# Attention phase: score production moved one tile ahead, with four score buffers and the two transpose-copy halves swapped between ScalarE and VectorE

A Trainium2 kernel in raw Bass, reviewed for correctness before it was run.

## The reference

~~~python
import numpy as np
import jax
import jax.numpy as jnp
def _softmax(x, axis=-1):
    return jax.nn.softmax(x, axis=axis)
def _gelu(x):
    return jax.nn.gelu(x, approximate=True)
def _silu(x):
    return jax.nn.silu(x)
def _sigmoid(x):
    return jax.nn.sigmoid(x)
def _layernorm(x, axis=-1, eps=1e-05):
    m = jnp.mean(x, axis=axis, keepdims=True)
    v = jnp.var(x, axis=axis, keepdims=True)
    return (x - m) / jnp.sqrt(v + eps)
def _scatter_add(tgt, idx, src, axis=0):
    return tgt.at[idx].add(src)
def _segment_sum(src, seg, n):
    return jax.ops.segment_sum(src, seg, n)
kernel_name = 'mk_seq_preln_d1_jaxref_r4_521079'
def setup_inputs(seed: int=0):
    np.random.seed(seed)
    _w = jnp.asarray
    def _L0_attn_setup():
        import jax, jax.numpy as jnp
        import numpy as np
        import math
        HIDDEN = 256
        HEADS = 16
        HEAD_DIM = HIDDEN // HEADS
        MAX_POS = 512
        BATCH = 2
        SEQ = 512
        key = jax.random.key(seed)
        ks = jax.random.split(key, 8)
        s = 0.02
        return {'hidden_states': jax.random.normal(ks[0], (BATCH, SEQ, HIDDEN), jnp.float32), 'Wq': jax.random.normal(ks[1], (HIDDEN, HIDDEN), jnp.float32) * s, 'bq': jnp.zeros((HIDDEN,), jnp.float32), 'Wk': jax.random.normal(ks[2], (HIDDEN, HIDDEN), jnp.float32) * s, 'bk': jnp.zeros((HIDDEN,), jnp.float32), 'Wv': jax.random.normal(ks[3], (HIDDEN, HIDDEN), jnp.float32) * s, 'bv': jnp.zeros((HIDDEN,), jnp.float32), 'dist_emb': jax.random.normal(ks[4], (2 * MAX_POS - 1, HEAD_DIM), jnp.float32) * s}
    _L0_attn_in = _L0_attn_setup()
    def _L0_ffn_setup():
        import jax, jax.numpy as jnp
        import numpy as np
        TOP_K = 2
        key = jax.random.key(seed)
        ks = jax.random.split(key, 7)
        B, L, D, H, E, S = (2, 512, 256, 128, 16, 512)
        s = lambda fan_in: (1.0 / np.sqrt(fan_in)).astype(np.float32)
        return {'x': jax.random.normal(ks[0], (B, L, D), jnp.float32), 'gate_w': jax.random.normal(ks[1], (E, D), jnp.float32) * s(D), 'w1': jax.random.normal(ks[2], (E, H, D), jnp.float32) * s(D), 'w2': jax.random.normal(ks[3], (E, D, H), jnp.float32) * s(H), 'sfc1': jax.random.normal(ks[4], (S, D), jnp.float32) * s(D), 'sfc2': jax.random.normal(ks[5], (S, D), jnp.float32) * s(D), 'sfc3': jax.random.normal(ks[6], (D, S), jnp.float32) * s(S)}
    _L0_ffn_in = _L0_ffn_setup()
    _d = {'L0_attn_hidden_states': _L0_attn_in['hidden_states'], 'L0_attn_Wq': _L0_attn_in['Wq'], 'L0_attn_bq': _L0_attn_in['bq'], 'L0_attn_Wk': _L0_attn_in['Wk'], 'L0_attn_bk': _L0_attn_in['bk'], 'L0_attn_Wv': _L0_attn_in['Wv'], 'L0_attn_bv': _L0_attn_in['bv'], 'L0_attn_dist_emb': _L0_attn_in['dist_emb'], 'L0_ffn_gate_w': _L0_ffn_in['gate_w'], 'L0_ffn_w1': _L0_ffn_in['w1'], 'L0_ffn_w2': _L0_ffn_in['w2'], 'L0_ffn_sfc1': _L0_ffn_in['sfc1'], 'L0_ffn_sfc2': _L0_ffn_in['sfc2'], 'L0_ffn_sfc3': _L0_ffn_in['sfc3']}
    _x0 = _d['L0_attn_hidden_states']
    _d['L0_attn_hidden_states'] = jax.random.normal(jax.random.fold_in(jax.random.key(seed), 1), (8, 1024, 256), dtype=_x0.dtype)
    del _x0
    return _d
def reference(L0_attn_hidden_states, L0_attn_Wq, L0_attn_bq, L0_attn_Wk, L0_attn_bk, L0_attn_Wv, L0_attn_bv, L0_attn_dist_emb, L0_ffn_gate_w, L0_ffn_w1, L0_ffn_w2, L0_ffn_sfc1, L0_ffn_sfc2, L0_ffn_sfc3):
    def _L0_attn_ref(hidden_states, Wq, bq, Wk, bk, Wv, bv, dist_emb):
        import jax, jax.numpy as jnp
        import numpy as np
        import math
        HIDDEN = 256
        HEADS = 16
        HEAD_DIM = HIDDEN // HEADS
        MAX_POS = 512
        BATCH = 2
        SEQ = 512
        B, S, H = hidden_states.shape
        q = (hidden_states @ Wq.T + bq).reshape(B, S, HEADS, HEAD_DIM)
        k = (hidden_states @ Wk.T + bk).reshape(B, S, HEADS, HEAD_DIM)
        v = (hidden_states @ Wv.T + bv).reshape(B, S, HEADS, HEAD_DIM)
        scores = jnp.einsum('bqhd,bkhd->bhqk', q, k) / math.sqrt(HEAD_DIM)
        pos_q = jnp.arange(S)
        distance = pos_q[:, None] - pos_q[None, :]
        pos_emb = dist_emb[MAX_POS - 1 + distance]
        scores = scores + jnp.einsum('bqhd,qkd->bhqk', q, pos_emb)
        scores = scores + jnp.einsum('bkhd,qkd->bhqk', k, pos_emb)
        probs = jax.nn.softmax(scores, axis=-1)
        ctx = jnp.einsum('bhqk,bkhd->bqhd', probs, v)
        return ctx.reshape(B, S, H)
    def _L0_ffn_ref(x, gate_w, w1, w2, sfc1, sfc2, sfc3):
        import jax, jax.numpy as jnp
        import numpy as np
        TOP_K = 2
        B, L, D = x.shape
        E = gate_w.shape[0]
        shared = jnp.einsum('bls,ds->bld', jax.nn.silu(jnp.einsum('bld,sd->bls', x, sfc1)) * jnp.einsum('bld,sd->bls', x, sfc2), sfc3)
        logits = jnp.einsum('bld,ed->ble', x, gate_w)
        top_w, top_idx = jax.lax.top_k(logits, TOP_K)
        top_w = jax.nn.softmax(top_w, axis=-1)
        xf = x.reshape(-1, D)
        T = xf.shape[0]
        idx = top_idx.reshape(T, TOP_K)
        wk = top_w.reshape(T, TOP_K)
        dispatch = jnp.zeros((T, E), xf.dtype).at[jnp.arange(T)[:, None], idx].add(wk)
        h = jax.nn.silu(jnp.einsum('td,ehd->teh', xf, w1))
        moe = jnp.einsum('teh,te,edh->td', h, dispatch, w2)
        return moe.reshape(B, L, D) + shared
    x = L0_attn_hidden_states
    x = x + _L0_attn_ref(_layernorm(x, axis=-1), L0_attn_Wq, L0_attn_bq, L0_attn_Wk, L0_attn_bk, L0_attn_Wv, L0_attn_bv, L0_attn_dist_emb)
    x = x + _L0_ffn_ref(_layernorm(x, axis=-1), L0_ffn_gate_w, L0_ffn_w1, L0_ffn_w2, L0_ffn_sfc1, L0_ffn_sfc2, L0_ffn_sfc3)
    return x
_drawn_inputs = setup_inputs
def setup_inputs(seed=0):
    import zlib
    import numpy as np
    out = dict(_drawn_inputs(seed))
    spreads = {'L0_attn_bq': (0.0, 0.8), 'L0_attn_bk': (0.0, 0.8), 'L0_attn_bv': (0.0, 0.1)}
    factors = {'L0_attn_Wq': 3.877, 'L0_attn_Wk': 3.768, 'L0_attn_dist_emb': 8.0}
    for name, (base, spread) in spreads.items():
        noise = np.random.default_rng([zlib.crc32(name.encode()), seed]).standard_normal(out[name].shape)
        drawn = base * np.exp(spread * noise) if base else spread * noise
        out[name] = jnp.asarray(drawn.astype(out[name].dtype))
    for name, factor in factors.items():
        out[name] = (out[name] * factor).astype(out[name].dtype)
    return out
~~~

## The kernel before

This version passed the check below.

Parts that the change does not touch are left out, as marked.

~~~python
from contextlib import ExitStack
import numpy as np
import concourse.bass as bass
from concourse import mybir
from concourse.alu_op_type import AluOpType as ALU
FP32 = mybir.dt.float32
BF16 = mybir.dt.bfloat16
U32 = mybir.dt.uint32
ACT = mybir.ActivationFunctionType
AXIS = mybir.AxisListType
P = 128
B, S, D = 8, 1024, 256
H, DH = 16, 16
BH = B * H
E, F = 16, 128
SH = 512
MAX_POS = 512
TABLE = 2 * S
EPS = 1e-5
DC = D // P
TOK = 512
TT = TOK // P
GROUPS = B * S // TOK
KT = S // P
PART_A = (0, 0, 1, 1, 0, 2)
PART_B = (0, 1, 0, 1, 2, 0)
ROWS = len(PART_A) * DH
HQ = 64
WIN = HQ + P - 1
def wait_count(engine, semaphore, count):
    if not (isinstance(count, int) and count <= 0):
        engine.wait_ge(semaphore, count)
def wait_apart(engine, semaphore, count, passed):
    wait_count(engine, semaphore, count)
    if not isinstance(count, int):
        engine.sem_inc(passed, 1)
def _bank_pair(ctx, nc, name):
    return ctx.enter_context(nc.psum_tensor(name, [P, 2, 512], FP32))
def project(nc, io, scratch):
    with ExitStack() as ctx:
        def sb(name, shape, dt=FP32):
            return ctx.enter_context(nc.sbuf_tensor(name, shape, dt))
        def sem(name):
            return ctx.enter_context(nc.semaphore(name))
# ... lines 45 to 62 left out
        psT = ctx.enter_context(nc.psum_tensor("p_psT", [P, DC, TOK], FP32))
        psQK = ctx.enter_context(nc.psum_tensor("psQK", [P, 4, TOK], FP32))
        psV = ctx.enter_context(nc.psum_tensor("psV", [P, TT, D], FP32))
# ... lines 66 to 75 left out
        STORES = 3 * len(PART_A) + 1
        with nc.Block() as block:
            @block.sync
            def _(sp):
# ... lines 80 to 100 left out
                def store(b, par):
# ... lines 102 to 106 left out
                    sp.wait_ge(part3, g + 1)
                    for rows, pattern, first in (("q_a", PART_A, 0), ("k_a", PART_A, 2), ("k_b", PART_B, 2)):
                        for i, part in enumerate(pattern):
                            dst = scratch[rows][i, bass.ds(b * H, H), :, par * TOK:(par + 1) * TOK]
                            sp.dma_start(dst.rearrange("(half h) d s -> (h d) half s", half=2),
                                         parts[:, par, part, first:first + 2, :]).then_inc(stored[par], 16)
                load_x(0, 0)
                load_x(0, 1)
# ... lines 115 to 138 left out
            def _(dve):
# ... lines 140 to 142 left out
                nc.vector.tensor_copy(table[:, 1, end:TABLE], table[:, 1, end - 1:end].to_broadcast([DH, TABLE - end])).then_inc(table_step, 1)
                first = S - MAX_POS
                nc.vector.tensor_copy(table[:, 0, 0:first], table[:, 0, first:first + 1].to_broadcast([DH, first])).then_inc(table_step, 1)
                nc.vector.memset(table[:, 0, TABLE - 1:TABLE], 0.0).then_inc(table_step, 1)
                dve.wait_ge(table_step, 3)
# ... lines 148 to 186 left out
            def _(pe):
                pe.wait_ge(weights_in, 7 * 16)
                with pe.Fori(0, B) as b:
                    for par in range(2):
# ... lines 191 to 198 left out
                        for slot in range(4):
                            w, half = (wq, wk)[slot // 2], slot % 2
                            for c in range(DC):
                                ins = nc.tensor.matmul(psQK[:, slot, :], w[:, c, half * P:(half + 1) * P], xT[:, par, c, :],
                                                       start=c == 0, stop=c == DC - 1)
                            ins.then_inc(qk_psum, 1)
# ... lines 205 to 210 left out
            @block.scalar
            def _(act):
                act.wait_ge(weights_in, 7 * 16)
                act.wait_ge(bias_set, 1)
                with act.Fori(0, B) as b:
                    for par in range(2):
                        g = b * 2 + par
                        act.wait_ge(xT_psum, g + 1)
                        nc.scalar.activation(xT[:, par], psT[:, :, :], ACT.Copy).then_inc(xT_ready, 1)
                        act.wait_ge(rest1, g)
                        for slot in range(4):
                            bias, scale = ((bias_q, 1.0), (bias_k4, -0.25))[slot // 2]
                            act.wait_ge(qk_psum, g * 4 + slot + 1)
                            nc.scalar.activation(qk32[:, slot * TOK:(slot + 1) * TOK], psQK[:, slot, :], ACT.Identity,
                                                 bias=bias[:, slot % 2:slot % 2 + 1], scale=scale).then_inc(qk32_ready, 1)
                        act.wait_ge(qk32_ready, g * 4 + 4)
                        act.wait_ge(stored[par], b * STORES * 16)
                        nc.scalar.activation(parts[:, par, 0].rearrange("p a t -> p (a t)"), qk32[:, :], ACT.Copy).then_inc(part1, 1)
def position(nc, scratch):
    PER_BLOCK = 4
    QQ = S // (HQ * PER_BLOCK)
    BLOCKS = QQ * KT
    STEPS = 8
    QS, KS = HQ // STEPS, P // STEPS
    PARTS = 4
    PQ = HQ // PARTS
    GROUPS6 = len(PART_A)
    with ExitStack() as ctx:
        def sb(name, shape, dt=FP32):
            return ctx.enter_context(nc.sbuf_tensor(name, shape, dt))
        def sem(name):
            return ctx.enter_context(nc.semaphore(name))
        queries = [sb(f"queries{h}", [ROWS, BH, HQ], BF16) for h in range(PER_BLOCK)]
        keys = sb("keys", [ROWS, BH, P], BF16)
        falling = [sb(f"falling{i}", [ROWS, WIN], BF16) for i in range(2)]
        rising = [sb(f"rising{i}", [ROWS, WIN], BF16) for i in range(2)]
# ... lines 247 to 256 left out
        with nc.Block() as block:
            @block.sync
            def _(sp):
                def load_queries(qq, h):
                    for g in range(GROUPS6):
                        first = (qq * PER_BLOCK + h) * HQ
                        sp.dma_start(queries[h][g * DH:(g + 1) * DH, :, :],
                                     scratch["q_a"][g, :, :, first:first + HQ].rearrange("h d s -> d h s")).then_inc(queries_in[h], 16)
                def load_keys(kt):
                    for g in range(GROUPS6):
# ... lines 267 to 271 left out
                def load_rising(qq, kt, h):
                    sp.dma_start(rising[h % 2][:, :], scratch["tables"][1, :, bass.ds((S - P + (qq * PER_BLOCK + h) * HQ) - kt * P, WIN)]
                                 ).then_inc(rising_in[h % 2], 16)
                def block_of(qq, kt, nxt, last=False):
                    for h in range(PER_BLOCK):
                        m = (kt + qq * KT) * PER_BLOCK + h
                        wait_apart(sp, q_terms, (m + 2) * STEPS, sp_passed)
                        load_falling(*((qq, kt) if h < 1 else nxt), (h + 3) % PER_BLOCK)
                        if h == PER_BLOCK - 1 and not last:
                            wait_apart(sp, k_terms, (m + 1) * STEPS, sp_passed)
                            load_keys(nxt[1])
                        wait_apart(sp, k_added, (m + 1) * STEPS, sp_passed)
                        for part in range(PARTS):
                            first = qq * PER_BLOCK * HQ + h * HQ + part * PQ
                            sp.dma_start(scratch["z"][first // (S // 2)][:, first % (S // 2):first % (S // 2) + PQ, bass.ds(kt * P, P)],
                                         z[h % 2][:, part * PQ:(part + 1) * PQ, :]).then_inc(z_out[h % 2][part], 16)
                        load_rising(*((qq, kt) if h < 2 else nxt), (h + 2) % PER_BLOCK)
# ... lines 289 to 300 left out
                for qq in range(QQ):
                    with sp.Fori(0, KT - 1) as kt:
                        block_of(qq, kt, (qq, kt + 1))
                    block_of(qq, KT - 1, (qq + 1, 0) if qq < QQ - 1 else (0, 0), last=qq == QQ - 1)
                for i in range(2):
                    for part in range(PARTS):
# ... lines 307 to 310 left out
            def _(pe):
                def query_terms(m, h, step):
                    wait_count(pe, q_copied, m * STEPS + step - 1)
                    for i in range(QS):
                        q = step * QS + i
                        ins = nc.tensor.matmul(q_ps[step % 2][:, i // 4, (i % 4) * P:(i % 4 + 1) * P], queries[h][:, :, q],
                                               falling[h % 2][:, HQ - 1 - q:HQ - 1 - q + P], start=True, stop=True)
                    ins.then_inc(q_terms, 1)
                def key_terms(m, h, step):
                    pe.wait_ge(k_added, m * STEPS + max(step - 1, 0))
                    for i in range(KS):
                        k = step * KS + i
                        ins = nc.tensor.matmul(k_ps[step % 2][:, i // 8, (i % 8) * HQ:(i % 8 + 1) * HQ], keys[:, :, k],
                                               rising[h % 2][:, P - 1 - k:P - 1 - k + HQ], start=True, stop=True)
                    ins.then_inc(k_terms, 1)
                pe.wait_ge(queries_in[0], GROUPS6 * 16)
                pe.wait_ge(falling_in[0], 16)
                for step in range(STEPS):
                    query_terms(0, 0, step)
                with pe.Fori(0, BLOCKS) as n:
                    pe.wait_ge(keys_in, (n + 1) * GROUPS6 * 16)
                    for h in range(PER_BLOCK):
                        m = n * PER_BLOCK + h
                        pe.wait_ge(rising_in[h % 2], (n * 2 + h // 2 + 1) * 16)
                        pe.wait_ge(falling_in[(h + 1) % 2], (n * 2 + (h + 1) // 2 + 1) * 16)
                        quarter = n // KT if h < PER_BLOCK - 1 else ((n + 1) % BLOCKS) // KT
                        pe.wait_ge(queries_in[(h + 1) % PER_BLOCK], (quarter + 1) * GROUPS6 * 16)
                        for step in range(STEPS):
                            query_terms(m + 1, (h + 1) % PER_BLOCK, step)
                            key_terms(m, h, step)
            @block.scalar
            def _(act):
                def copy(m, h, step):
                    act.wait_ge(q_terms, m * STEPS + step + 1)
                    nc.scalar.activation(z[h % 2][:, step * QS:(step + 1) * QS, :],
                                         q_ps[step % 2][:, :, :].rearrange("p a (q k) -> p (a q) k", k=P), ACT.Copy).then_inc(q_copied, 1)
                for step in range(STEPS):
                    copy(0, 0, step)
                with act.Fori(0, BLOCKS) as n:
                    for h in range(PER_BLOCK):
                        for step in range(STEPS):
                            if step % (STEPS // PARTS) == 0:
                                act.wait_ge(z_out[(h + 1) % 2][step // (STEPS // PARTS)], (n * 2 + (h + 1) // 2) * 16)
                            copy(n * PER_BLOCK + h + 1, (h + 1) % PER_BLOCK, step)
            @block.vector
            def _(dve):
                with dve.Fori(0, BLOCKS) as n:
                    for h in range(PER_BLOCK):
                        m = n * PER_BLOCK + h
                        dve.wait_ge(q_copied, (m + 1) * STEPS)
                        for step in range(STEPS):
                            dve.wait_ge(k_terms, m * STEPS + step + 1)
                            part = z[h % 2][:, :, step * KS:(step + 1) * KS].rearrange("p q k -> p k q")
                            nc.vector.tensor_tensor(part, k_ps[step % 2][:, :, :].rearrange("p a (k q) -> p (a k) q", q=HQ),
                                                    part, ALU.add).then_inc(k_added, 1)
def attend(nc, io, scratch, ctx_all):
    GT = 4
    VW = 32
    HALF = KT // 2
    ZSLOTS = 4
    with ExitStack() as ctx:
        def sb(name, shape, dt=FP32):
            return ctx.enter_context(nc.sbuf_tensor(name, shape, dt))
        def sem(name):
            return ctx.enter_context(nc.semaphore(name))
        ident = sb("a_ident", [P, P])
        q_rows = [sb(f"q_rows{i}", [ROWS, S], BF16) for i in range(2)]
        k_rows = [sb(f"k_rows{i}", [ROWS, S], BF16) for i in range(2)]
        z = [sb(f"a_z{i}", [P, S]) for i in range(ZSLOTS)]
        scores = [sb(f"scores{i}", [P, S]) for i in range(2)]
        minus_max = sb("minus_max", [P, GT])
        probs = [sb(f"probs{i}", [P, S]) for i in range(2)]
        probs_t = [sb(f"probs_t{i}", [P, KT, GT * P]) for i in range(2)]
        v_batch = sb("v_batch", [P, 2, KT, H, DH])
        v_head = [sb(f"v_head{i}", [P, KT, VW]) for i in range(2)]
        pv_sb = sb("pv_sb", [P, P])
        inv_sum = sb("inv_sum", [P, GT])
        qk_ps = [_bank_pair(ctx, nc, f"qk_ps{i}") for i in range(2)]
        pt_ps = [ctx.enter_context(nc.psum_tensor(f"pt_ps{i}", [P, HALF, P], FP32)) for i in range(2)]
        pv_ps = ctx.enter_context(nc.psum_tensor("pv_ps", [P, 512], FP32))
        back_ps = ctx.enter_context(nc.psum_tensor("back_ps", [P, 512], FP32))
        ident_in, v_in, v_head_ready, v_head_set = sem("ident_in"), sem("v_in"), sem("v_head_ready"), sem("v_head_set")
        rows_in = [sem(f"rows_in{i}") for i in range(2)]
        z_in = [sem(f"z_in{i}") for i in range(ZSLOTS)]
        dve_passed, pool_passed = sem("a_dve_passed"), sem("a_pool_passed")
        qk_done, scores_ready, exp_done = sem("qk_done"), sem("scores_ready"), sem("exp_done")
        transposed = [sem(f"transposed{i}") for i in range(2)]
        copied = [sem(f"copied{i}") for i in range(2)]
        pv_done, pv_copied, back_done, inv_ready, ctx_written = (
            sem(n) for n in ("pv_done", "pv_copied", "back_done", "inv_ready", "ctx_written"))
        with nc.Block() as block:
            @block.sync
            def _(sp):
                def load_rows(h, slot):
                    for rows, name in ((q_rows, "q_a"), (k_rows, "k_b")):
                        sp.dma_start(rows[slot][:, :], scratch[name][:, bass.ds(h, 1)].rearrange("g o d s -> (g o) d s")
                                     ).then_inc(rows_in[slot], 16)
                def load_z(h, t):
                    sp.dma_start(z[t % ZSLOTS][:, :], scratch["z"][t // HALF][bass.ds(h, 1), (t % HALF) * P:(t % HALF + 1) * P, :].rearrange(
                        "o q k -> (o q) k")).then_inc(z_in[t % ZSLOTS], 16)
                def head(h, slot, last=False):
                    if not last:
                        wait_count(sp, qk_done, h * KT)
                        load_rows(h + 1, 1 - slot)
                    for t in range(KT):
                        if not (last and t >= KT - ZSLOTS):
                            sp.wait_ge(scores_ready, h * KT + t + 1)
                            load_z(h + (t + ZSLOTS) // KT, (t + ZSLOTS) % KT)
                sp.dma_start(ident[:, :], io["ident"]).then_inc(ident_in, 16)
                load_rows(0, 0)
                for t in range(ZSLOTS):
                    load_z(0, t)
                head(0, 0)
                with sp.Fori(0, BH // 2 - 1) as i:
                    head(i * 2 + 1, 1)
                    head(i * 2 + 2, 0)
                head(BH - 1, 1, last=True)
            @block.gpsimd
            def _(pool):
                def load_v(b):
                    pool.dma_start(v_batch[:, bass.ds(b % 2, 1)].rearrange("p o t h d -> p (o t) (h d)"),
                                   scratch["v"][bass.ds(b % B, 1)].rearrange("o p t n -> (o p) t n")).then_inc(v_in, 16)
                def head_v(b, h):
                    for slot in range(2):
                        n = b * H + h
                        wait_apart(pool, pv_done, n * 2 - 1 + slot, pool_passed)
                        nc.gpsimd.tensor_copy(v_head[slot][:, :, 0:DH],
                                              v_batch[:, bass.ds(b % 2, 1), :, bass.ds(h, 1), :].rearrange("p o t i d -> p (o t i) d")
                                              ).then_inc(v_head_ready, 1)
                for slot in range(2):
                    nc.gpsimd.memset(v_head[slot][:, :, :], 0.0).then_inc(v_head_set, 1)
                pool.wait_ge(v_head_set, 2)
                for slot in range(2):
                    nc.gpsimd.memset(v_head[slot][:, :, DH:DH + 1], 1.0).then_inc(v_head_set, 1)
                pool.wait_ge(v_head_set, 4)
                load_v(0)
                pool.wait_ge(v_in, 16)
                head_v(0, 0)
                with pool.Fori(1, H) as h:
                    head_v(0, h)
                with pool.Fori(1, B) as b:
                    load_v(b)
                    wait_apart(pool, v_in, b * 16 + 16, pool_passed)
                    with pool.Fori(0, H) as h:
                        head_v(b, h)
            @block.tensor
            def _(pe):
                def scores_of(h, t, slot):
                    n = h * KT + t
                    if t == 0:
                        pe.wait_ge(rows_in[slot], (h // 2 + 1) * 32)
                    for c in range(S // 512):
                        ins = nc.tensor.matmul(qk_ps[t % 2][:, c, :], q_rows[slot][:, t * P:(t + 1) * P],
                                               k_rows[slot][:, c * 512:(c + 1) * 512], start=True, stop=True)
                    ins.then_inc(qk_done, 1)
                def transpose_probs(h, t):
                    n = h * KT + t
                    if isinstance(n, int) and n == 0:
                        pe.wait_ge(exp_done, 1)
                    for half in range(2):
                        wait_count(pe, copied[half], n)
                        for k in range(HALF):
                            kt = half * HALF + k
                            ins = nc.tensor.transpose(pt_ps[half][:, k, :], probs[t % 2][:, kt * P:(kt + 1) * P], ident[:, :])
                        ins.then_inc(transposed[half], 1)
                def products(g, slot, part):
                    if part == 0:
                        pe.wait_ge(v_head_ready, g + 1)
                    for kt in range(part * 2, part * 2 + 2):
                        for j in range(GT):
                            ins = nc.tensor.matmul(pv_ps[j * VW:(j + 1) * VW, 0:P], v_head[slot][:, kt, :],
                                                   probs_t[slot][:, kt, j * P:(j + 1) * P], start=kt == 0, stop=kt == KT - 1)
                    if part == GT - 1:
                        ins.then_inc(pv_done, 1)
                def transpose_back(g):
                    nc.tensor.transpose(back_ps[:, 0:P], pv_sb[:, :], ident[:, :]).then_inc(back_done, 1)
                def head(h, slot, first=False, last=False):
                    for t in range(KT):
                        g = h * 2 + t // GT
                        transpose_probs(h, t)
                        if t < KT - 2:
                            scores_of(h, t + 2, slot)
                        elif not last:
                            scores_of(h + 1, t + 2 - KT, 1 - slot)
                        if not (first and t < GT):
                            products(g - 1, 1 - t // GT, t % GT)
                        if not first and t % GT == 1:
                            transpose_back(g - 2)
                pe.wait_ge(ident_in, 16)
                scores_of(0, 0, 0)
                scores_of(0, 1, 0)
                head(0, 0, first=True)
                with pe.Fori(0, BH // 2 - 1) as i:
                    head(i * 2 + 1, 1)
                    head(i * 2 + 2, 0)
                head(BH - 1, 1, last=True)
                groups = BH * 2
                pe.wait_ge(pv_copied, groups - 1)
                pe.wait_ge(ctx_written, groups - 2)
                transpose_back(groups - 2)
                for half in range(2):
                    pe.wait_ge(copied[half], BH * KT)
                for part in range(GT):
                    products(groups - 1, 1, part)
                pe.wait_ge(pv_copied, groups)
                pe.wait_ge(ctx_written, groups - 1)
                transpose_back(groups - 1)
            @block.scalar
            def _(act):
                def exponentials(h, t):
                    n = h * KT + t
                    act.wait_ge(scores_ready, n + 1)
                    nc.scalar.activation(probs[t % 2][:, :], scores[t % 2][:, :], ACT.Exp, scale=-1.0,
                                         bias=minus_max[:, t % GT:t % GT + 1]).then_inc(exp_done, 1)
                def copy_half(h, t):
                    n, g = h * KT + t, h * 2 + t // GT
                    act.wait_ge(transposed[0], n + 1)
                    nc.scalar.activation(probs_t[t // GT][:, 0:HALF, (t % GT) * P:(t % GT + 1) * P], pt_ps[0][:, :, :],
                                         ACT.Copy).then_inc(copied[0], 1)
                def copy_products(g):
                    act.wait_ge(pv_done, g + 1)
                    nc.scalar.activation(pv_sb[:, :], pv_ps[:, 0:P], ACT.Copy).then_inc(pv_copied, 1)
                def head(h, first=False):
                    for t in range(KT):
                        exponentials(h, t)
                        if t % GT == 0 and not first:
                            copy_products(h * 2 + t // GT - 2)
                        if t > 0:
                            copy_half(h, t - 1)
                        elif not first:
                            copy_half(h - 1, KT - 1)
                head(0, first=True)
                with act.Fori(0, BH // 2 - 1) as i:
                    head(i * 2 + 1)
                    head(i * 2 + 2)
                head(BH - 1)
                groups = BH * 2
                copy_products(groups - 2)
                copy_half(BH - 1, KT - 1)
                copy_products(groups - 1)
            @block.vector
            def _(dve):
                def add_positions(h, t):
                    n = h * KT + t
                    dve.wait_ge(z_in[t % ZSLOTS], (h * 2 + t // ZSLOTS + 1) * 16)
                    wait_apart(dve, qk_done, n + 1, dve_passed)
                    nc.vector.tensor_tensor_reduce(
                        out=scores[t % 2][:, :], in0=qk_ps[t % 2][:, :, :].rearrange("p a k -> p (a k)"), in1=z[t % ZSLOTS][:, :],
                        scale=1.0, scalar=3.0e38, op0=ALU.add, op1=ALU.min,
                        accum_out=minus_max[:, t % GT:t % GT + 1]).then_inc(scores_ready, 1)
                def copy_half(h, t):
                    n, g = h * KT + t, h * 2 + t // GT
                    dve.wait_ge(transposed[1], n + 1)
                    nc.vector.tensor_copy(probs_t[t // GT][:, HALF:KT, (t % GT) * P:(t % GT + 1) * P], pt_ps[1][:, :, :]
                                          ).then_inc(copied[1], 1)
                def normalise(h, g, half):
                    dve.wait_ge(back_done, g + 1)
                    back = back_ps[:, 0:P].rearrange("q (j v) -> q j v", v=VW)
                    nc.vector.reciprocal(inv_sum[:, :], back[:, :, DH]).then_inc(inv_ready, 1)
                    dve.wait_ge(inv_ready, g + 1)
                    out = ctx_all[:, bass.ds(h, 1), half * GT:(half + 1) * GT, :].rearrange("p o j d -> p (o j) d")
                    nc.vector.tensor_tensor(out, back[:, :, 0:DH], inv_sum[:, :, None].to_broadcast([P, GT, DH]), ALU.mult
                                            ).then_inc(ctx_written, 1)
                def head(h, first=False):
                    for t in range(KT):
                        add_positions(h, t)
                        if t > 0:
                            copy_half(h, t - 1)
                        elif not first:
                            copy_half(h - 1, KT - 1)
                        if t % GT == 2 and not first:
                            normalise(h - 1, h * 2 + t // GT - 2, t // GT)
                head(0, first=True)
                with dve.Fori(0, BH // 2 - 1) as i:
                    head(i * 2 + 1)
                    head(i * 2 + 2)
                head(BH - 1)
                groups = BH * 2
                copy_half(BH - 1, KT - 1)
                normalise(BH - 1, groups - 2, 0)
                normalise(BH - 1, groups - 1, 1)
def mix(nc, io, ctx_all):
    SU = SH // P
    UNITS = SU + E
    with ExitStack() as ctx:
        def sb(name, shape, dt=FP32):
            return ctx.enter_context(nc.sbuf_tensor(name, shape, dt))
        def sem(name):
            return ctx.enter_context(nc.semaphore(name))
        ident = sb("m_ident", [P, P])
        ident16 = sb("m_ident16", [P, P], BF16)
        select = sb("select", [3 * E, E, P], BF16)
        iota = sb("iota", [P, TT, E])
        minus_half = sb("m_minus_half", [P, TT])
        gate = sb("gate", [P, DC, E])
        w1 = sb("w1_sb", [P, DC, E, F])
        w2 = sb("w2_sb", [P, E, D])
        sfc1, sfc2 = (sb(n, [P, DC, SH]) for n in ("sfc1_sb", "sfc2_sb"))
        sfc3 = sb("sfc3_sb", [P, SU, D])
        x_sb = sb("m_x", [P, 2, TT, D])
        x2 = sb("x2", [P, 2, TT, D])
        xn = sb("m_xn", [P, TT, D])
        stats = sb("m_stats", [P, TT, 6])
        moments = sb("m_moments", [P, TT, 2])
        var_eps = sb("m_var_eps", [P, TT])
        rstd = sb("m_rstd", [P, TT])
        xT = sb("m_xT", [P, DC, TOK])
        logits = sb("logits", [P, TT, E])
        top = sb("top", [P, TT, 8])
        top_at = sb("top_at", [P, TT, 8], U32)
        top_atf = sb("top_atf", [P, TT, 2])
        gap = sb("gap", [P, TT])
        gap_exp = sb("gap_exp", [P, TT])
        gap_exp1 = sb("gap_exp1", [P, TT])
        weight = sb("weight", [P, 2, TT])
        hit = sb("hit", [P, 2, TT, E])
        hit_w = sb("hit_w", [P, 2, TT, E])
        dispatch = sb("dispatch", [P, TT, E])
        left = sb("left", [P, 2, TT, E])
        dispatch_parts = sb("dispatch_parts", [P, TT, 3, E], BF16)
        dispatch_t = sb("dispatch_t", [3 * E, TOK], BF16)
        silu = [sb(f"silu{i}", [P, TOK]) for i in range(2)]
        hidden = [sb(f"hidden{i}", [P, TOK]) for i in range(2)]
        y_sb = sb("y_sb", [P, TT, D])
        psT = ctx.enter_context(nc.psum_tensor("m_psT", [P, DC, TOK], FP32))
        logits_ps = psT[:, 0, 0:TT * E].rearrange("p (t e) -> p t e", e=E)
        dispatch_ps = psT[0:3 * E, 1, 0:TOK // 2].bitcast(BF16)
        first_ps = [ctx.enter_context(nc.psum_tensor(f"first_ps{i}", [P, TOK], FP32)) for i in range(2)]
        second_ps = [ctx.enter_context(nc.psum_tensor(f"second_ps{i}", [P, TOK], FP32)) for i in range(2)]
        y_ps = ctx.enter_context(nc.psum_tensor("y_ps", [P, TT, D], FP32))
        weights_in, consts_set = sem("m_weights_in"), sem("m_consts_set")
        x_in = [sem("m_x_in0"), sem("m_x_in1")]
        x2_ready, stat_step, var_ready, rstd_ready, xn_ready = (
            sem(n) for n in ("x2_ready", "m_stat_step", "m_var_ready", "m_rstd_ready", "m_xn_ready"))
        xT_psum, xT_ready, logits_done, gate_step, gap_ready, gap_exp_ready = (
            sem(n) for n in ("m_xT_psum", "m_xT_ready", "logits_done", "gate_step", "gap_ready", "gap_exp_ready"))
        parts_ready, dispatch_psum, dispatch_ready = sem("parts_ready"), sem("dispatch_psum"), sem("dispatch_ready")
        unit_in, silu_ready, hidden_ready, unit_out = sem("unit_in"), sem("silu_ready"), sem("hidden_ready"), sem("unit_out")
        dve_passed, pe_passed = sem("m_dve_passed"), sem("m_pe_passed")
        y_ready, y_out = sem("y_ready"), sem("y_out")
        STAT_STEPS = 2 * TT
        GATE_STEPS = 12 + 2 * TT
# ... lines 653 to 655 left out
        with nc.Block() as block:
            @block.sync
            def _(sp):
# ... lines 659 to 667 left out
                for name, dst in loads:
                    src = io[name]
                    if name in ("gate_t", "sfc1_t", "sfc2_t", "sfc3_t"):
                        src = src.rearrange("(c p) n -> p c n", p=P)
                    elif name == "w1_t":
                        src = src.rearrange("e (c p) f -> p c e f", p=P)
                        for c in range(DC):
                            sp.dma_start(dst[:, c], src[:, c]).then_inc(weights_in, 16)
                        continue
                    elif name == "w2_t":
                        src = src.rearrange("e f d -> f e d")
                    sp.dma_start(dst, src).then_inc(weights_in, 16)
# ... lines 680 to 777 left out
            def _(pe):
                pe.wait_ge(weights_in, (len(loads) + 1) * 16)
                def unit_products(g, u):
# ... lines 781 to 792 left out
                    else:
                        ins = nc.tensor.matmul(second_ps[u % 2][:, :], select[:, u - SU, :], dispatch_t[:, :], start=True, stop=True)
                    ins.then_inc(unit_in, 1)
                def unit_output(g, u):
# ... lines 797 to 800 left out
                    for t in range(TT):
                        ins = nc.tensor.matmul(y_ps[:, t, :], hidden[u % 2][:, t * P:(t + 1) * P], w,
                                               start=u == 0 and t % 2 == 0, stop=u == UNITS - 1, skip_group_check=True)
                    ins.then_inc(unit_out, 1)
                with pe.Fori(0, GROUPS) as g:
# ... lines 806 to 829 left out
            @block.scalar
            def _(act):
                with act.Fori(0, GROUPS) as g:
                    act.wait_ge(xT_psum, g + 1)
                    act.wait_ge(unit_in, g * UNITS)
                    nc.scalar.activation(xT[:, :, :], psT[:, :, :], ACT.Copy).then_inc(xT_ready, 1)
                    act.wait_ge(gap_ready, g + 1)
                    nc.scalar.activation(gap_exp[:, :], gap[:, :], ACT.Exp).then_inc(gap_exp_ready, 1)
                    for u in range(UNITS):
                        n = g * UNITS + u
                        if u == SU:
                            act.wait_ge(dispatch_psum, g + 1)
                            nc.scalar.activation(dispatch_t[:, :], dispatch_ps, ACT.Copy).then_inc(dispatch_ready, 1)
                        act.wait_ge(unit_in, n + 1)
                        if u >= 2:
                            act.wait_ge(hidden_ready, n - 1)
                        else:
                            act.wait_ge(hidden_ready, g * UNITS)
                        nc.scalar.activation(silu[u % 2][:, :], first_ps[u % 2][:, :], ACT.Silu).then_inc(silu_ready, 1)
def build(nc, io, phases=("project", "position", "attend", "mix")):
    scratch = {
        "q_a": nc.dram_tensor("q_a", [len(PART_A), BH, DH, S], BF16).ap(),
        "k_a": nc.dram_tensor("k_a", [len(PART_A), BH, DH, S], BF16).ap(),
        "k_b": nc.dram_tensor("k_b", [len(PART_B), BH, DH, S], BF16).ap(),
        "tables": nc.dram_tensor("tables", [2, ROWS, TABLE], BF16).ap(),
        "v": nc.dram_tensor("v_all", [B, P, KT, D], FP32).ap(),
        "z": [nc.dram_tensor(f"z_all{i}", [BH, S // 2, S], FP32).ap() for i in range(2)],
# ... lines 857 to 859 left out
    with nc.sbuf_tensor("ctx_all", [P, BH, KT, DH], FP32) as ctx_all:
        attend(nc, io, scratch, ctx_all)
        mix(nc, io, ctx_all)
def kernel(L0_attn_hidden_states, L0_attn_Wq, L0_attn_bq, L0_attn_Wk, L0_attn_bk, L0_attn_Wv, L0_attn_bv,
# ... lines 864 to 881 left out
    }
    nc = bacc.Bacc("TRN2", target_bir_lowering=False, num_devices=1)
    io, in_map = {}, {}
    for name, a in arrays.items():
        a = np.ascontiguousarray(a)
        in_map[f"in_{name}"] = a
        io[name] = nc.dram_tensor(f"in_{name}", a.shape, mybir.dt.from_np(a.dtype), kind="ExternalInput").ap()
    io["out"] = nc.dram_tensor("out_x", [B, S, D], FP32, kind="ExternalOutput").ap()
# ... lines 890 to 892 left out
~~~

## The change

The change deepens the software pipeline of `attend`. VectorE adds the position terms one query tile ahead of the exponentials, into four `scores` buffers instead of two. TensorE issues the score matmuls for tile n+2 before the transposes of tile n, so it has work while the exponentials and copies finish. The evacuation of transposed halves is swapped, so that ScalarE's copy of half 1 carries both the exponential's completion and the last read of `probs`, and both `copied` waits now stand ahead of the transposes.

~~~diff
--- before.py
+++ after.py
@@ -376,9 +376,9 @@
         ident = sb("a_ident", [P, P])
         q_rows = [sb(f"q_rows{i}", [ROWS, S], BF16) for i in range(2)]
         k_rows = [sb(f"k_rows{i}", [ROWS, S], BF16) for i in range(2)]
         z = [sb(f"a_z{i}", [P, S]) for i in range(ZSLOTS)]
-        scores = [sb(f"scores{i}", [P, S]) for i in range(2)]
+        scores = [sb(f"scores{i}", [P, S]) for i in range(GT)]
         minus_max = sb("minus_max", [P, GT])
         probs = [sb(f"probs{i}", [P, S]) for i in range(2)]
         probs_t = [sb(f"probs_t{i}", [P, KT, GT * P]) for i in range(2)]
         v_batch = sb("v_batch", [P, 2, KT, H, DH])
@@ -468,8 +468,9 @@
                     if isinstance(n, int) and n == 0:
                         pe.wait_ge(exp_done, 1)
                     for half in range(2):
                         wait_count(pe, copied[half], n)
+                    for half in range(2):
                         for k in range(HALF):
                             kt = half * HALF + k
                             ins = nc.tensor.transpose(pt_ps[half][:, k, :], probs[t % 2][:, kt * P:(kt + 1) * P], ident[:, :])
                         ins.then_inc(transposed[half], 1)
@@ -486,13 +487,13 @@
                     nc.tensor.transpose(back_ps[:, 0:P], pv_sb[:, :], ident[:, :]).then_inc(back_done, 1)
                 def head(h, slot, first=False, last=False):
                     for t in range(KT):
                         g = h * 2 + t // GT
-                        transpose_probs(h, t)
                         if t < KT - 2:
                             scores_of(h, t + 2, slot)
                         elif not last:
                             scores_of(h + 1, t + 2 - KT, 1 - slot)
+                        transpose_probs(h, t)
                         if not (first and t < GT):
                             products(g - 1, 1 - t // GT, t % GT)
                         if not first and t % GT == 1:
                             transpose_back(g - 2)
@@ -519,15 +520,15 @@
             def _(act):
                 def exponentials(h, t):
                     n = h * KT + t
                     act.wait_ge(scores_ready, n + 1)
-                    nc.scalar.activation(probs[t % 2][:, :], scores[t % 2][:, :], ACT.Exp, scale=-1.0,
+                    nc.scalar.activation(probs[t % 2][:, :], scores[t % GT][:, :], ACT.Exp, scale=-1.0,
                                          bias=minus_max[:, t % GT:t % GT + 1]).then_inc(exp_done, 1)
                 def copy_half(h, t):
                     n, g = h * KT + t, h * 2 + t // GT
-                    act.wait_ge(transposed[0], n + 1)
-                    nc.scalar.activation(probs_t[t // GT][:, 0:HALF, (t % GT) * P:(t % GT + 1) * P], pt_ps[0][:, :, :],
-                                         ACT.Copy).then_inc(copied[0], 1)
+                    act.wait_ge(transposed[1], n + 1)
+                    nc.scalar.activation(probs_t[t // GT][:, HALF:KT, (t % GT) * P:(t % GT + 1) * P], pt_ps[1][:, :, :],
+                                         ACT.Copy).then_inc(copied[1], 1)
                 def copy_products(g):
                     act.wait_ge(pv_done, g + 1)
                     nc.scalar.activation(pv_sb[:, :], pv_ps[:, 0:P], ACT.Copy).then_inc(pv_copied, 1)
                 def head(h, first=False):
@@ -554,38 +555,42 @@
                     n = h * KT + t
                     dve.wait_ge(z_in[t % ZSLOTS], (h * 2 + t // ZSLOTS + 1) * 16)
                     wait_apart(dve, qk_done, n + 1, dve_passed)
                     nc.vector.tensor_tensor_reduce(
-                        out=scores[t % 2][:, :], in0=qk_ps[t % 2][:, :, :].rearrange("p a k -> p (a k)"), in1=z[t % ZSLOTS][:, :],
+                        out=scores[t % GT][:, :], in0=qk_ps[t % 2][:, :, :].rearrange("p a k -> p (a k)"), in1=z[t % ZSLOTS][:, :],
                         scale=1.0, scalar=3.0e38, op0=ALU.add, op1=ALU.min,
                         accum_out=minus_max[:, t % GT:t % GT + 1]).then_inc(scores_ready, 1)
                 def copy_half(h, t):
                     n, g = h * KT + t, h * 2 + t // GT
-                    dve.wait_ge(transposed[1], n + 1)
-                    nc.vector.tensor_copy(probs_t[t // GT][:, HALF:KT, (t % GT) * P:(t % GT + 1) * P], pt_ps[1][:, :, :]
-                                          ).then_inc(copied[1], 1)
+                    dve.wait_ge(transposed[0], n + 1)
+                    nc.vector.tensor_copy(probs_t[t // GT][:, 0:HALF, (t % GT) * P:(t % GT + 1) * P], pt_ps[0][:, :, :]
+                                          ).then_inc(copied[0], 1)
                 def normalise(h, g, half):
                     dve.wait_ge(back_done, g + 1)
                     back = back_ps[:, 0:P].rearrange("q (j v) -> q j v", v=VW)
                     nc.vector.reciprocal(inv_sum[:, :], back[:, :, DH]).then_inc(inv_ready, 1)
                     dve.wait_ge(inv_ready, g + 1)
                     out = ctx_all[:, bass.ds(h, 1), half * GT:(half + 1) * GT, :].rearrange("p o j d -> p (o j) d")
                     nc.vector.tensor_tensor(out, back[:, :, 0:DH], inv_sum[:, :, None].to_broadcast([P, GT, DH]), ALU.mult
                                             ).then_inc(ctx_written, 1)
-                def head(h, first=False):
+                def head(h, first=False, last=False):
                     for t in range(KT):
-                        add_positions(h, t)
+                        if t < KT - 1:
+                            add_positions(h, t + 1)
+                        elif not last:
+                            add_positions(h + 1, 0)
                         if t > 0:
                             copy_half(h, t - 1)
                         elif not first:
                             copy_half(h - 1, KT - 1)
                         if t % GT == 2 and not first:
                             normalise(h - 1, h * 2 + t // GT - 2, t // GT)
+                add_positions(0, 0)
                 head(0, first=True)
                 with dve.Fori(0, BH // 2 - 1) as i:
                     head(i * 2 + 1)
                     head(i * 2 + 2)
-                head(BH - 1)
+                head(BH - 1, last=True)
                 groups = BH * 2
                 copy_half(BH - 1, KT - 1)
                 normalise(BH - 1, groups - 2, 0)
                 normalise(BH - 1, groups - 1, 1)
~~~

## The check

The check is the build for the chip, then a run in the instruction-level simulator with its race detector on. The run must end, and the outputs must be finite and agree with the reference within bounds. The ways it can end:

A. it passes
B. a data race: two accesses to the same memory (SBUF, PSUM or DRAM) that nothing orders, a PSUM bank conflict among them
C. a semaphore race: a wait that different increments can meet, or an increment or clear that is not ordered with a wait and can change what the wait sees
D. deadlock or hang: instructions wait on each other for ever, whether the build finds the cycle, the simulator stops, or the run times out
E. NaN or inf turns up in an output or on the way
F. wrong values: finite, but they differ from the reference by more than the check allows
G. a read of memory that was never written or still holds another tile's data, or an access out of bounds
H. the build refuses the kernel: no space, an operand or instruction that the hardware rules do not allow, or a check of the builder such as low-precision accumulation
I. the chip stops the program with an error

## The review, before the run

Notation: n = h*KT + t, and g is a group of four tiles. `attend` is shown whole, so every wait in it is visible.

**`qk_ps` (least trust).** TensorE writes it in `scores_of`, and VectorE reads it in `add_positions`. `scores_of` waits only on `rows_in`, and only at t == 0. It has no wait that the bank pair is free, so the guard must come from an earlier wait in TensorE's stream.

- Before the change, `transpose_probs(n)` stood ahead of `scores_of(n+2)`. Its waits (`exp_done >= 1` at n = 0, `copied[1] >= n` later) implied that `add_positions(n)` had finished.
- After the change, the wait ahead of `scores_of(n+2)` that counts here is one of `transpose_probs(n-1)`, namely `copied[0] >= n-1`. VectorE now runs `add_positions(n)` and then `copy_half(n-2)`, so from n = 2 on the wait still covers the read.
- At n = 0 nothing precedes it. TensorE runs `scores_of(0, 0, 0)`, `scores_of(0, 1, 0)`, then `head(0, 0, first=True)`, which begins with `scores_of(0, 2, 0)`. That writes `qk_ps[0]` with no wait after the initial `rows_in`. VectorE's `add_positions(0, 0)` waits for `qk_done >= 1` and `z_in`, then reads `qk_ps[0]`. Nothing orders this read before the overwrite.
- At n = 1, `scores_of(0, 3, 0)` writes `qk_ps[1]` after only `pe.wait_ge(exp_done, 1)`, since `wait_count(..., 0)` emits nothing. That proves `add_positions(0)` finished, but not `add_positions(1)`, which reads `qk_ps[1]`.

So the first two reuses of the bank pairs are unguarded. The Trainium skill's PSUM page also makes a TensorE write beside a VectorE read of one bank and quadrant a collision. If the overwrite wins, tile 0 gets tile 2's scores.

**`scores` and `minus_max`.** `add_positions(n+1)` reuses the slot of `exponentials(n-3)`. VectorE's preceding `copy_half(n-2)` waits for transposes(n-2), which waited for `copied[1] >= n-2`. ScalarE's `copy_half(n-3)` follows exp(n-2), so the slot is free.

**`probs`.** The transposes of n need exp(n). `copied[1] >= n` comes from ScalarE's `copy_half(n-1)`, issued after exp(n), and both waits now precede half 0. Exp(n) overwrites `probs[n % 2]` after `transposed[1] >= n-1`, when both halves of n-2 have been read. Safe.

**`pt_ps` and `probs_t`.** Both `copied` waits precede the transposes and the products of the same iteration. Copies into a reused `probs_t` slot wait for transposes issued after its last products. The swapped column ranges agree with the banks. Safe.

**`pv_ps`, `pv_sb`, `back_ps`.** ScalarE's `copied[1]` follows `copy_products`. `transpose_back` runs at t % 4 == 1 and `normalise` at 2, and later `copied[0]` waits cover the reuse. Safe.

**Counts and progress.** VectorE's `add_positions(n+1)` needs `qk_done >= n+2`, which TensorE reaches in iteration n-1 (before the loop for n = 0). Transposes(n) need copies of n-1, which need transposes(n-1). `last=True` skips tile BH*KT, so VectorE makes exactly BH*KT additions. SP's `load_z` still follows `scores_ready`. No cycle found.

**Semaphores.** Each `copied` and `transposed` semaphore keeps one incrementing engine. The `wait_apart` in `add_positions` is kept. Consecutive register waits on TensorE already occur in `position`.

**Space and rules.** The attend buffers come to about 164 KiB per partition with `ctx_all` at 64 KiB, up by 8 KiB. PSUM remains at 4 + 2 + 1 + 1 = 8 banks. Shapes, dtypes and numerics are unchanged.

The steady state closes, but the prologue does not. The race detector should report the matmul into `qk_ps[0]` against the `tensor_tensor_reduce` that reads it.

Chances: A 3%, B 91%, C 1%, D 1%, E 0.5%, F 2%, G 0.5%, H 0.5%, I 0.5%.

Forecast: B

## The result

The version failed with a data race.

~~~text
PsumBankConflict: PSUM bank conflict (core 0): DVE READ(qk_ps0) and the earlier PE WRITE(qk_ps0) both use PSUM bank 0, partitions 0-31, and nothing orders them: the earlier instruction is PE instruction #25029 and engine DVE is only synchronized with PE instructions through #25026. Two engines may not access one 2048-byte PSUM bank within the same 32-partition quadrant at the same time, reads included and whether or not their bytes overlap (here partitions 0-127 on PE and 0-127 on DVE): the bank is one single-ported RAM per partition and the hardware does not arbitrate. On trn2 the NEFF runs to completion and NRT reports TRAINIUM_NC_ERROR_TYPE_PSUM_COLLISION (NRT_EXEC_COMPLETED_WITH_ERR, code 1004), a colliding read can return corrupted data and a colliding Activation or DVE write is mostly dropped; measured for every pairing of a PE write, an Activation read or write and a DVE read or write in one block, clean across quadrants and across banks. Order the two with a semaphore wait, or put them on different banks. (neuron-cc's scheduler fences such pairs, in a pass concourse does not run; Tile serializes the accesses to each PSUM bank.)
Prior Instruction I-3426 :  PE Matmult out=[dt.float32@qk_ps0_set:[[1024, 128], [1, 512]]] in=[dt.bfloat16@k_rows0_set:[[1024, 96], [1, 512]], dt.bfloat16@q_rows0_set+256:[[1024, 96], [1, 128]]] start_tensor_calc=True stop_tensor_calc=True tile_size=(128, 128) tile_position=(0, 0) 
Current Instruction I-4364 : DVE TENSOR_TENSOR_REDUCE_ADD_MIN wait:S[qk_done]>=1 out=[dt.float32@scores0_set:[[1024, 128], [1, 1024]], dt.float32@minus_max_set:[[4, 128], [1, 1]]] in=[dt.float32@qk_ps0_set:[[1024, 128], [1, 1024]], dt.float32@a_z0_set:[[1024, 128], [1, 1024]], 300000000000000000000000000000000000000, 1] isa_opcode=174 verify=True op_name=TENSOR_TENSOR_REDUCE_ADD_MIN rd1_en=True subdim=0 shape=CustomDveShape.TTSS imm2=0.0 row=1 perf_max=0 stateful=False 
~~~

## The repair

A later version passed the same check. Against the failing version:

~~~diff
--- before.py
+++ after.py
@@ -453,18 +453,20 @@
                     wait_apart(pool, v_in, b * 16 + 16, pool_passed)
                     with pool.Fori(0, H) as h:
                         head_v(b, h)
             @block.tensor
             def _(pe):
                 def scores_of(h, t, slot):
                     n = h * KT + t
                     if t == 0:
                         pe.wait_ge(rows_in[slot], (h // 2 + 1) * 32)
+                    if isinstance(n, int) and n in (2, 3):
+                        pe.wait_ge(scores_ready, n - 1)
                     for c in range(S // 512):
                         ins = nc.tensor.matmul(qk_ps[t % 2][:, c, :], q_rows[slot][:, t * P:(t + 1) * P],
                                                k_rows[slot][:, c * 512:(c + 1) * 512], start=True, stop=True)
                     ins.then_inc(qk_done, 1)
                 def transpose_probs(h, t):
                     n = h * KT + t
                     if isinstance(n, int) and n == 0:
                         pe.wait_ge(exp_done, 1)
                     for half in range(2):
~~~

## Why

**The fault.** TensorE refills a `qk_ps` bank pair before VectorE has read it. `scores_of` has no wait that the pair is free. Its only wait is `pe.wait_ge(rows_in[slot], ...)`, and only at `t == 0`. Reuse is ordered only by waits that stand earlier in TensorE's stream.

**Before the change.** `transpose_probs(h, t)` stood ahead of `scores_of(h, t + 2, slot)`.
- At n = 0 it waited for `exp_done >= 1`. The exponential waits for `scores_ready`, so `add_positions` of tile 0 had read `qk_ps[0]`.
- Later it waited for `copied[1] >= n`, which VectorE incremented after `add_positions` of tile n.

**After the change.** The two calls are swapped, so `scores_of` for tile n+2 is covered by the waits of `transpose_probs` for tile n-1.
- From n = 2 on, `copied[0] >= n-1` is enough, because VectorE now runs `add_positions` one tile ahead, before that copy.
- At n = 0 no such wait has been issued.
- At n = 1 only `exp_done >= 1` has been issued, since `wait_count` drops a constant count of 0. That shows tile 0 was read, not tile 1.

**The message.** The read is `add_positions(0, 0)`: it waits for `qk_done >= 1` and writes `scores0` from `qk_ps0` and `a_z0`. The write is a matmul into `qk_ps0` with `q_rows0_set+256`. An even tile at column 256 is t = 2, so this is `scores_of(0, 2, 0)` with c = 0.

The instruction numbers agree, counting matmuls only.
- `qk_done` reaches 1 at the second matmul of `scores_of(0, 0, 0)`, which fits #25026.
- The two matmuls of `scores_of(0, 1, 0)` are #25027 and #25028.
- #25029 is the first matmul of `scores_of(0, 2, 0)`.

VectorE is ordered after #25026 and no further. In the other direction, nothing holds #25029 until the read is done. The tool names the write as the earlier of the two, so in this run the refill came first.

**The repair.** These lines in `scores_of` remove the fault:

- `if isinstance(n, int) and n in (2, 3):`
- `pe.wait_ge(scores_ready, n - 1)`

For tile 2 TensorE waits for `scores_ready >= 1`, and for tile 3 for `scores_ready >= 2`. The `tensor_tensor_reduce` that reads the bank pair raises that semaphore, so its reads of tiles 0 and 1 have finished. This orders the accesses themselves and is a cure, not a way round the checker.

The wait cannot close a cycle. Tiles 0 and 1 need `qk_done` of 1 and 2, and TensorE supplies both before `head(0, 0, first=True)`. Tiles inside the loop have a register `n`, and the constant tiles of the last head are far above 3, so no other tile gets the wait. The repaired version passed.

**Lines without a part in it.** The four `scores` buffers, the swap of the halves between ScalarE and VectorE, and the hoisted `copied` waits are unchanged by the repair. VectorE's lookahead is what makes the steady state safe with the new order.

**Not settled.** The run stopped at the first conflict. That the refill for tile 3 is unordered as well follows from the code; no report of it was seen, and a repair with a wait for tile 2 only is not run. Nor is it shown how far tile 0's scores would have been wrong.

## On a chip

Yes, it can do harm on a chip. The Trainium skill's PSUM page says that a TensorE write and a VectorE read of one bank and quadrant at the same time raise `PSUM_COLLISION` (status 1004), with wrong data for the reader. Even without an overlap in time, the code lets tile 2's products replace tile 0's before they are read, which gives wrong scores; neither was measured for this kernel.

## The review in hindsight

The review was right, in letter and in place. The deciding step was not to stop at the steady state: after finding that "from n = 2 on the wait still covers the read", it walked n = 0 and n = 1 separately and asked which wait had actually been issued.

It saw that `scores_of(0, 2, 0)` follows the two prologue calls with no wait in between. It also saw that `wait_count(..., 0)` emits nothing, so `exp_done >= 1` is the only cover at n = 1. The tool reported exactly the first of these two pairs, and the repair puts a wait on both tiles.

Its forecast of the report, the matmul into `qk_ps[0]` against the `tensor_tensor_reduce`, matches the message.

## What to carry to other kernels

When a producer is moved ahead of a call whose waits also guarded its buffer, name the wait that now covers each reuse. Then check the first trips one by one, until that wait has been issued with a count that proves the read: a wait for an earlier tile may not exist there, or its count may be 0 and be dropped. Here the steady state was covered and the prologue was not, and an explicit wait on the reader's own completion semaphore for just those first reuses mended it; check also that such a wait cannot close a cycle. For PSUM, count the guard by bank, because a read beside a TensorE write in one bank and quadrant is already a conflict.
